# Extending the unsplit fp32 opening of a three-layer CIN kernel from three groups to five, with the weight waits adjusted

A Trainium2 kernel in raw Bass, reviewed for correctness before it was run.

## The reference

~~~python
import numpy as np
import jax
import jax.numpy as jnp
def _softmax(x, axis=-1):
    return jax.nn.softmax(x, axis=axis)
def _gelu(x):
    return jax.nn.gelu(x, approximate=True)
def _silu(x):
    return jax.nn.silu(x)
def _sigmoid(x):
    return jax.nn.sigmoid(x)
def _layernorm(x, axis=-1, eps=1e-05):
    m = jnp.mean(x, axis=axis, keepdims=True)
    v = jnp.var(x, axis=axis, keepdims=True)
    return (x - m) / jnp.sqrt(v + eps)
def _scatter_add(tgt, idx, src, axis=0):
    return tgt.at[idx].add(src)
def _segment_sum(src, seg, n):
    return jax.ops.segment_sum(src, seg, n)
kernel_name = 'mk_rec_standalone_d1_rec_r8_cf6735'
def setup_inputs(seed: int=0):
    np.random.seed(seed)
    _w = jnp.asarray
    def _rec_inputs():
        import jax
        import jax.numpy as jnp
        _rk = jax.random.key(seed)
        r_sparse_embed = -0.000928989 + 1.00043 * jax.random.normal(jax.random.fold_in(_rk, 1), (512, 32, 16), jnp.float32)
        return r_sparse_embed
    r_sparse_embed = _rec_inputs()
    def _L0_rec_setup():
        import jax, jax.numpy as jnp
        import numpy as np
        NUM_FIELD = 32
        EMBED_DIM = 16
        BATCH = 256
        def _cin(x0, conv_params, split_flags):
            B, _, D = x0.shape
            x = x0
            results = []
            for (W, b), split in zip(conv_params, split_flags):
                h = x.shape[1]
                z = jnp.einsum('bhd,bmd->bhmd', x, x0).reshape(B, h * x0.shape[1], D)
                xk = jax.nn.relu(jnp.einsum('oc,bcd->bod', W, z) + b[None, :, None])
                if split:
                    half = xk.shape[1] // 2
                    x, xk = (xk[:, :half], xk[:, half:])
                else:
                    x = xk
                results.append(xk)
            return jnp.sum(jnp.concatenate(results, axis=1), axis=2)
        key = jax.random.key(seed)
        ks = jax.random.split(key, 6)
        def xavier(k, shape):
            fan_in, fan_out = (shape[1], shape[0])
            lim = np.sqrt(6.0 / (fan_in + fan_out))
            return jax.random.uniform(k, shape, jnp.float32, -lim, lim)
        sparse_embed = jax.random.normal(ks[0], (BATCH, NUM_FIELD, EMBED_DIM), jnp.float32)
        W1 = xavier(ks[1], (128, NUM_FIELD * 32))
        W2 = xavier(ks[2], (128, NUM_FIELD * 64))
        W3 = xavier(ks[3], (128, NUM_FIELD * 64))
        Wo = jax.random.normal(ks[4], (1, 256), jnp.float32) * np.sqrt(2.0 / (256 + 1))
        return {'sparse_embed': sparse_embed, 'W1': W1, 'b1': jnp.zeros((128,), jnp.float32), 'W2': W2, 'b2': jnp.zeros((128,), jnp.float32), 'W3': W3, 'b3': jnp.zeros((128,), jnp.float32), 'Wo': Wo, 'bo': jnp.zeros((1,), jnp.float32)}
    _L0_rec_all = _L0_rec_setup()
    _L0_rec_in = {k: v for k, v in _L0_rec_all.items() if k in ('W1', 'b1', 'W2', 'b2', 'W3', 'b3', 'Wo', 'bo')}
    del _L0_rec_all
    return {'r_sparse_embed': r_sparse_embed, 'L0_rec_W1': _L0_rec_in['W1'], 'L0_rec_b1': _L0_rec_in['b1'], 'L0_rec_W2': _L0_rec_in['W2'], 'L0_rec_b2': _L0_rec_in['b2'], 'L0_rec_W3': _L0_rec_in['W3'], 'L0_rec_b3': _L0_rec_in['b3'], 'L0_rec_Wo': _L0_rec_in['Wo'], 'L0_rec_bo': _L0_rec_in['bo']}
def reference(r_sparse_embed, L0_rec_W1, L0_rec_b1, L0_rec_W2, L0_rec_b2, L0_rec_W3, L0_rec_b3, L0_rec_Wo, L0_rec_bo):
    import jax
    import jax.numpy as jnp
    def _L0_rec_ref(sparse_embed, W1, b1, W2, b2, W3, b3, Wo, bo):
        import jax, jax.numpy as jnp
        import numpy as np
        NUM_FIELD = 32
        EMBED_DIM = 16
        BATCH = 256
        def _cin(x0, conv_params, split_flags):
            B, _, D = x0.shape
            x = x0
            results = []
            for (W, b), split in zip(conv_params, split_flags):
                h = x.shape[1]
                z = jnp.einsum('bhd,bmd->bhmd', x, x0).reshape(B, h * x0.shape[1], D)
                xk = jax.nn.relu(jnp.einsum('oc,bcd->bod', W, z) + b[None, :, None])
                if split:
                    half = xk.shape[1] // 2
                    x, xk = (xk[:, :half], xk[:, half:])
                else:
                    x = xk
                results.append(xk)
            return jnp.sum(jnp.concatenate(results, axis=1), axis=2)
        pooled = _cin(sparse_embed, [(W1, b1), (W2, b2), (W3, b3)], [True, True, False])
        return pooled @ Wo.T + bo
    y = _L0_rec_ref(r_sparse_embed, L0_rec_W1, L0_rec_b1, L0_rec_W2, L0_rec_b2, L0_rec_W3, L0_rec_b3, L0_rec_Wo, L0_rec_bo)
    return y
_drawn_inputs = setup_inputs
def setup_inputs(seed=0):
    import zlib
    import numpy as np
    out = dict(_drawn_inputs(seed))
    spreads = {'L0_rec_b1': (0.0, 0.1), 'L0_rec_b2': (0.0, 0.1), 'L0_rec_b3': (0.0, 0.1)}
    factors = {}
    for name, (base, spread) in spreads.items():
        noise = np.random.default_rng([zlib.crc32(name.encode()), seed]).standard_normal(out[name].shape)
        drawn = base * np.exp(spread * noise) if base else spread * noise
        out[name] = jnp.asarray(drawn.astype(out[name].dtype))
    for name, factor in factors.items():
        out[name] = (out[name] * factor).astype(out[name].dtype)
    return out
~~~

## The kernel before

This version passed the check below.

~~~python
from contextlib import ExitStack
import concourse.bass as bass
from concourse import mybir
F32 = mybir.dt.float32
F32R = mybir.dt.float32r
ALU = mybir.AluOpType
ACT = mybir.ActivationFunctionType
AX_X = mybir.AxisListType.X
P = 128
Q = 32
D = 16
BATCH = 512
N = BATCH * D
CH = 512
NCHUNK = N // CH
SAMPLES = CH // D
EARLY = BATCH - SAMPLES
HALF = 64
X_HALF = {1: slice(0, HALF), 2: slice(HALF, P)}
RESULTS = {1: slice(HALF, P), 2: slice(0, HALF), 3: slice(0, P)}
GT = 4
RING = 3
SPLIT = {1: (2,), 2: (3, 3, 3, 3), 3: (3, 3, 3, 3)}
BY_DVE = {1: (1,), 2: (1, 0, 1, 0), 3: (1, 0, 1, 0)}
ZX_BANK = {0: 1, 1: 0, 3: 1, 5: 0, 7: 1}
X_TILE = {1: 2, 2: 3, 3: 3}
POOL_TILE = {1: 3, 2: 1, 3: 1}
QUARTER = {1: 1, 2: 0, 3: 0}
ROWS = 2 * Q
PARTS = 3
ZT = 4
GROUPS = {layer: len(s) for layer, s in SPLIT.items()}
PER_ITER = sum(GROUPS.values())
DVE_PER_ITER = sum(n for by_dve in BY_DVE.values() for n in by_dve)
FIRST = {1: 0, 2: GROUPS[1], 3: GROUPS[1] + GROUPS[2]}
NATIVE_GROUPS = 3
NATIVE_CUT = 2
BSLOTS = 3
XSLOTS = 2
NAT1 = GT - SPLIT[1][0]
XT = GT + 2
XQ = GT
XREP = GT + 1
LOOP = (4, NCHUNK - 2)
LAYERS = {1: (2, 1, 3), 2: (3, 1, 2)}
DIRECT = {2: (1, 1), 3: (1, 0)}
HALVED = 3
def tile_places(layer):
    native = [(g, t) for g, s in enumerate(SPLIT[layer]) for t in range(GT - s)]
    split = [(g, t) for g, s in enumerate(SPLIT[layer]) for t in range(GT - s, GT)]
    return native, split
def split_part(layer, part):
    if layer == 1:
        return slice(0, sum(SPLIT[1]))
    middle = sum(SPLIT[layer][:GROUPS[layer] // 2])
    return (slice(0, middle), slice(middle, sum(SPLIT[layer])))[part]
def layers_of(i):
    return [layer for layer in in_order(i) if exists(i - layer + 1)]
def in_order(i):
    return LAYERS.get(i, (1, 2, 3)) if isinstance(i, int) else (1, 2, 3)
def positions(i):
    return [FIRST[layer] + g for layer in in_order(i) for g in range(GROUPS[layer])]
def groups_before(i):
    if isinstance(i, int) and (i < 2 or i > NCHUNK):
        return sum(GROUPS[layer] for k in range(i) for layer in layers_of(k))
    return i * PER_ITER + (sum(GROUPS[layer] for k in range(2) for layer in layers_of(k)) - 2 * PER_ITER)
def dve_tiles_before(i):
    if isinstance(i, int) and (i < 2 or i > NCHUNK):
        return sum(by_dve for k in range(i) for *_, by_dve in dve_tiles(k))
    return i * DVE_PER_ITER + (sum(by_dve for k in range(2) for *_, by_dve in dve_tiles(k)) - 2 * DVE_PER_ITER)
def dve_tiles(i):
    order = [(layer, g) for layer in layers_of(i) for g in range(GROUPS[layer])]
    return [(layer, g, 0 if is_native(groups_before(i) + k) else BY_DVE[layer][g])
            for k, (layer, g) in enumerate(order)]
def groups_through(layer, c):
    i = c + layer - 1
    if isinstance(i, int):
        here = layers_of(i)
        return groups_before(i) + sum(GROUPS[k] for k in here[:here.index(layer) + 1])
    return groups_before(i) + FIRST[layer] + GROUPS[layer]
def is_native(q):
    return isinstance(q, int) and q < NATIVE_GROUPS
def i_is(i, number):
    return isinstance(i, int) and i == number
def exists(chunk):
    return not isinstance(chunk, int) or 0 <= chunk < NCHUNK
def steps(i):
    found, q, e = [], groups_before(i), dve_tiles_before(i)
    for layer, g, by_dve in dve_tiles(i):
        found.append((FIRST[layer] + g, layer, g, q + len(found), e))
        e = e + by_dve
    return found
def parts_of(layer, g):
    by_dve = BY_DVE[layer][g]
    return GT - SPLIT[layer][g], GT + QUARTER[layer] - by_dve, by_dve
def slot_of(i, k):
    return (groups_before(i) + k) % RING if isinstance(i, int) else k % RING
assert groups_before(2) % RING == 0 and PER_ITER % RING == 0
def iterate(engine, body, last):
    for i in range(LOOP[0]):
        body(i)
    with engine.Fori(LOOP[0], LOOP[1]) as i:
        body(i)
    for i in range(LOOP[1], last + 1):
        body(i)
def cin_kernel(nc, xt, pick, w1, w2, w3, cols, bo, out):
    with ExitStack() as ctx:
        def sb(name, shape, dt=F32):
            return ctx.enter_context(nc.sbuf_tensor(name, shape, dt))
        def sem(name):
            return ctx.enter_context(nc.semaphore(name))
        nat = {layer: len(tile_places(layer)[0]) for layer in (1, 2, 3)}
        spl = {layer: len(tile_places(layer)[1]) for layer in (1, 2, 3)}
        w1_sb = sb("w1_sb", [P, 2 * GT + 2, P])
        w_raw = {1: sb("w1_sum", [P, GT * GROUPS[1], P]), 2: sb("w2_raw", [P, GT * GROUPS[2], P]),
                 3: sb("w3_raw", [P, GT * GROUPS[3], P])}
        wh = {layer: sb(f"w{layer}_high", [P, spl[layer], P], F32R) for layer in (1, 2, 3)}
        wl = {layer: sb(f"w{layer}_low", [P, spl[layer], P], F32R) for layer in (1, 2, 3)}
        wq_raw = w1_sb[:, 2 * GT:, :]
        wq = sb("wq", [P, 2, P], F32R)
        cols_sb = sb("cols_sb", [P, 5])
        bo_sb = sb("bo_sb", [1, 1])
        shifted = sb("shifted", [P, XSLOTS * XT * CH])
        b_fac = sb("b_fac", [P, BSLOTS * 8 * CH])
        z = sb("z", [P, RING, ZT, CH])
        zh = sb("zh", [P, RING, PARTS, CH], F32R)
        zl = sb("zl", [P, RING, PARTS, CH], F32R)
        x_out = {layer: sb(f"x{layer}_sb", [P, CH]) for layer in (1, 2)}
        results12 = sb("results12", [P, CH])
        results3 = sb("results3", [P, CH])
        a_rep = {2: sb("a2_rep", [P, 2, CH]), 3: sb("a3_rep", [P, 2, CH])}
        z_fifth = results3
        pick_sb = w_raw[3][0:Q, 0:2 * GT, :]
        pooled12 = sb("pooled12", [P, BATCH + SAMPLES])
        pooled3 = sb("pooled3", [P, BATCH])
        terms = sb("terms", [P, EARLY])
        ones = sb("ones", [P, 1])
        out_sb = sb("out_sb", [1, BATCH])
        def psum(name, shape):
            return ctx.enter_context(nc.psum_tensor(name, shape, F32))
        x_ps = psum("x_ps", [P, CH])
        a_ps = psum("a_ps", [P, 2, CH])
        zx_ps = psum("zx_ps", [P, 2, CH])
        y_ps = {layer: psum(f"y{layer}_ps", [P, CH]) for layer in (1, 2, 3)}
        w1_loaded = sem("w1_loaded")
        w1_rest_loaded = sem("w1_rest_loaded")
        w_loaded = {2: (sem("w2_loaded"), sem("w2_rest_loaded")),
                    3: (sem("w3_loaded"), sem("w3_rest_loaded"))}
        cols_loaded = sem("cols_loaded")
        bo_loaded = sem("bo_loaded")
        w1_summed = sem("w1_summed")
        w1_rest_summed = sem("w1_rest_summed")
        w_rounded = {layer: sem(f"w{layer}_rounded") for layer in (1, 2, 3)}
        w_split = {layer: sem(f"w{layer}_split") for layer in (1, 2, 3)}
        wq_rounded = sem("wq_rounded")
        wq_made = sem("wq_made")
        x0_loaded = sem("x0_loaded")
        x_loaded = sem("x_loaded")
        fields_loaded = sem("fields_loaded")
        pick_loaded = sem("pick_loaded")
        b0_picked = sem("b0_picked")
        b0_made = sem("b0_made")
        b_half_loaded = {c: (sem(f"b{c}_loaded"), sem(f"b{c}_rest_loaded")) for c in range(1, HALVED)}
        b_loaded = sem("b_loaded")
        x_in_psum = sem("x_in_psum")
        a_spread = {2: (sem("a2_0_spread"), sem("a2_1_spread")),
                    3: (sem("a3_0_spread"), sem("a3_1_spread"))}
        a_in_psum = {2: (sem("a2_0_in_psum"), sem("a2_1_in_psum")),
                     3: (sem("a3_0_in_psum"), sem("a3_1_in_psum"))}
        z_native_ready = sem("z_native_ready")
        z_ready = sem("z_ready")
        zh_ready = sem("zh_ready")
        zl_ready = sem("zl_ready")
        zx_ready = sem("zx_ready")
        zxh_ready = sem("zxh_ready")
        zxl_ready = sem("zxl_ready")
        pick_banks = (zx_ps[:, 0, :], zx_ps[:, 1, :], x_ps[:], y_ps[3][:])
        z_fifth_ready = sem("z_fifth_ready")
        group_used = sem("group_used")
        x_ready = {layer: sem(f"x{layer}_ready") for layer in (1, 2)}
        results_ready = {layer: sem(f"results{layer}_ready") for layer in (1, 2, 3)}
        pooled12_done = sem("pooled12_done")
        pooled3_done = sem("pooled3_done")
        zeros_set = sem("zeros_set")
        ones_set = sem("ones_set")
        terms_made = sem("terms_made")
        last_begun = sem("last_begun")
        out_summed = sem("out_summed")
        out_ready = sem("out_ready")
        out_stored = sem("out_stored")
        LAST = (NCHUNK - 1) * ROWS * CH
        X_DMAS, B_DMAS, A_DMAS = 8, 4, (2, 3)
        def bank(layer, c):
            return y_ps[2] if layer == 3 and i_is(c, NCHUNK - 1) else y_ps[layer]
        block = ctx.enter_context(nc.Block())
        @block.sync
        def _(sp):
            def rows_of(c, first, partitions, tiles):
                run = bass.AP(xt.tensor, first * CH, partitions + tiles[:-1] + [[1, LAST + tiles[-1][1]]])
                n = bass.ds(c * (ROWS * CH), tiles[-1][1])
                return run[:, n] if len(tiles) == 1 else run[:, :, n]
            def load_x(c):
                if not isinstance(c, int) or c > 1:
                    sp.wait_ge(x_loaded, (c - 1) * (16 * X_DMAS))
                place = (c % XSLOTS) * (XT * CH)
                loaded = x0_loaded if i_is(c, 0) else x_loaded
                for r in range(P // Q):
                    sp.dma_start(shifted[Q * r:Q * r + Q, bass.ds(place, GT * CH)],
                                 rows_of(c, GT * r, [[CH, Q]], [[1, GT * CH]])).then_inc(loaded, 16)
                    if r > 0 or not i_is(c, 0):
                        load_ends(c, r, place, loaded)
            def load_ends(c, r, place, loaded):
                ends = shifted[Q * r:Q * r + Q, bass.ds(place + XQ * CH, 2 * CH)].rearrange("p (t n) -> p t n", t=2)
                sp.dma_start(ends, rows_of(c, Q // 2, [[CH, Q]], [[Q // 2 * CH, 2], [1, CH]])).then_inc(loaded, 16)
            def load_b(c, parts=None):
                if not isinstance(c, int) or c > HALVED:
                    sp.wait_ge(b_loaded, (c - HALVED) * (16 * B_DMAS))
                if not isinstance(c, int) or c >= BSLOTS:
                    sp.wait_ge(z_native_ready, groups_before(c))
                for j, end, loaded in parts or ((0, 8, b_loaded),):
                    size = (end - j) * CH
                    dst = b_fac[:, bass.ds((c % BSLOTS) * (8 * CH) + j * CH, size)]
                    for m in range(4):
                        sp.dma_start(dst[Q * m:Q * m + Q], rows_of(c, 8 * m + j, [[0, Q]], [[1, size]])
                                     ).then_inc(loaded, 16)
            def spread(layer, c, halves=(0, 1)):
                sp.wait_ge(x_ready[layer], c + 1)
                top = X_HALF[layer].start
                for k, to, rows, count in ((0, 0, 0, 2), (0, 2, 0, 2), (1, 1, 0, 2), (1, 3, 0, 1), (1, 0, 1, 1)):
                    if k in halves:
                        sp.dma_start(a_rep[layer + 1][Q * to:Q * (to + count), k, :],
                                     x_out[layer][top + Q * rows:top + Q * (rows + count), :]
                                     ).then_inc(a_spread[layer + 1][k], 16)
            def load_w(layer, w, part):
                middle = nat[layer] + split_part(layer, 0).stop
                tiles = slice(0, middle) if part == 0 else slice(middle, GT * GROUPS[layer])
                sp.dma_start(w_raw[layer][:, tiles, :], w[:, tiles, :]).then_inc(w_loaded[layer][part], 16)
            def load_b_half(c, j):
                load_b(c, ((4 * j, 4 * j + 4, b_half_loaded[c][j]),))
            load_ends(0, 0, 0, fields_loaded)
            sp.dma_start(pick_sb, pick).then_inc(pick_loaded, 16)
            load_x(0)
            sp.dma_start(w1_sb[:, 0:2 * NAT1], w1[:, 0:2 * NAT1]).then_inc(w1_loaded, 16)
            sp.dma_start(w1_sb[:, 2 * NAT1:], w1[:, 2 * NAT1:]).then_inc(w1_rest_loaded, 16)
            sp.dma_start(cols_sb[:], cols).then_inc(cols_loaded, 16)
            load_w(2, w2, 0)
            load_w(2, w2, 1)
            load_x(1)
            sp.wait_ge(b0_picked, 2 * GT)
            load_w(3, w3, 0)
            load_w(3, w3, 1)
            sp.wait_ge(x_ready[1], 1)
            load_x(2)
            load_b_half(1, 0)
            load_b_half(1, 1)
            spread(2, 0, (1,))
            load_b_half(2, 0)
            spread(1, 1)
            load_b_half(2, 1)
            load_x(3)
            sp.dma_start(bo_sb[:], bo).then_inc(bo_loaded, 16)
            def body(i):
                if i_is(i, 0) or i_is(i, 1):
                    return
                if exists(i):
                    spread(1, i)
                if exists(i + 2):
                    load_x(i + 2)
                if exists(i - 1):
                    spread(2, i - 1)
                if exists(i + 1):
                    load_b(i + 1)
            iterate(sp, body, NCHUNK)
            sp.wait_ge(out_ready, 2)
            sp.dma_start(out.rearrange("b o -> o b"), out_sb[:]).then_inc(out_stored, 16)
            sp.wait_ge(out_stored, 16)
        @block.scalar
        def _(act):
            def x_to_psum(c):
                act.wait_ge(x_loaded, c * (16 * X_DMAS))
                nc.scalar.activation(x_ps[:], shifted[:, bass.ds((c % XSLOTS) * (XT * CH) + XREP * CH, CH)], ACT.Copy
                                     ).then_inc(x_in_psum, 1)
            def a_to_psum(layer, half, c):
                if isinstance(c, int) and c < DIRECT[layer][half]:
                    act.wait_ge(x_ready[layer - 1], c + 1)
                    top = X_HALF[layer - 1].start
                    size = (HALF, Q)[half]
                    for to, row in (((0, 0), (HALF, 0)), ((Q, 0), (2 * Q, Q), (3 * Q, 0), (0, Q)))[half]:
                        copy = nc.scalar.activation(a_ps[to:to + size, half, :],
                                                    x_out[layer - 1][top + row:top + row + size, :], ACT.Copy)
                    copy.then_inc(a_in_psum[layer][half], 1)
                    return
                act.wait_ge(a_spread[layer][half], (c + 1 - DIRECT[layer][half]) * (16 * A_DMAS[half]))
                nc.scalar.activation(a_ps[:, half, :], a_rep[layer][:, half, :], ACT.Copy
                                     ).then_inc(a_in_psum[layer][half], 1)
            def x_to_sbuf(layer, c):
                act.wait_ge(group_used, groups_through(layer, c))
                if i_is(c, 0) and layer == 1:
                    act.wait_ge(cols_loaded, 16)
                x = X_HALF[layer]
                for half in range(2):
                    if isinstance(c, int) and 0 < c <= DIRECT[layer + 1][half]:
                        act.wait_ge(a_in_psum[layer + 1][half], c)
                nc.scalar.activation(x_out[layer][x, :], bank(layer, c)[x, :], ACT.Relu,
                                     bias=cols_sb[x, layer - 1:layer]).then_inc(x_ready[layer], 1)
            def results_to_sbuf(layer, c):
                results, rows = (results12, results12, results3)[layer - 1], RESULTS[layer]
                if layer == 2:
                    act.wait_ge(pooled12_done, c + 1)
                elif not isinstance(c, int) or c > 0:
                    act.wait_ge(pooled12_done if layer == 1 else pooled3_done, c)
                nc.scalar.activation(results[rows, :], bank(layer, c)[rows, :], ACT.Relu,
                                     bias=cols_sb[rows, layer - 1:layer]).then_inc(results_ready[layer], 1)
            def y_to_sbuf(layer, c):
                if layer < 3:
                    x_to_sbuf(layer, c)
                else:
                    act.wait_ge(group_used, groups_through(layer, c))
                results_to_sbuf(layer, c)
            def b_from_psum(half):
                for j in range(GT * half, GT * half + GT):
                    act.wait_ge(b0_picked, j + 1)
                    nc.scalar.activation(b_fac[:, j * CH:(j + 1) * CH], pick_banks[j % GT], ACT.Copy
                                         ).then_inc(b0_made, 1)
            def round_w(layer, part):
                if layer > 1:
                    act.wait_ge(w_loaded[layer][part], 16)
                tiles = split_part(layer, part)
                nc.scalar.activation(wh[layer][:, tiles, :], w_raw[layer][:, nat[layer]:, :][:, tiles, :], ACT.Copy
                                     ).then_inc(w_rounded[layer], 1)
            b_from_psum(0)
            act.wait_ge(w1_rest_summed, 1)
            nc.scalar.activation(wq[:], wq_raw, ACT.Copy).then_inc(wq_rounded, 1)
            round_w(1, 0)
            round_w(2, 0)
            round_w(2, 1)
            def body(i):
                here = {step[0]: (step, k) for k, step in enumerate(steps(i))}
                for pos in positions(i):
                    if pos in here and not is_native(here[pos][0][3]):
                        (pos, layer, g, q, e), k = here[pos]
                        slot, (native, end, by_dve) = slot_of(i, k), parts_of(layer, g)
                        act.wait_ge(z_ready, q + 1)
                        nc.scalar.activation(zh[:, slot, 0:end - native, :], z[:, slot, native:end, :], ACT.Copy
                                             ).then_inc(zh_ready, 1)
                        if by_dve:
                            act.wait_ge(zx_ready, e + 1)
                            nc.scalar.activation(zh[:, slot, end - native, :], zx_ps[:, ZX_BANK[pos], :], ACT.Copy
                                                 ).then_inc(zxh_ready, 1)
                    if i_is(i, 0):
                        if pos == 0:
                            x_to_sbuf(1, 0)
                            a_to_psum(2, 0, 0)
                            b_from_psum(1)
                            a_to_psum(2, 1, 0)
                            results_to_sbuf(1, 0)
                        continue
                    if i_is(i, 1):
                        if pos == 3:
                            round_w(3, 0)
                        if pos == 4:
                            x_to_psum(1)
                            round_w(3, 1)
                        if pos == 0:
                            x_to_sbuf(2, 0)
                            a_to_psum(3, 0, 0)
                        continue
                    if i_is(i, 2):
                        if pos == 6:
                            a_to_psum(3, 1, 0)
                            results_to_sbuf(2, 0)
                            y_to_sbuf(1, 1)
                        if pos == 7:
                            a_to_psum(2, 0, 1)
                            x_to_psum(2)
                        if pos == 0:
                            a_to_psum(2, 1, 1)
                        if pos == 2:
                            y_to_sbuf(1, 2)
                        if pos == 4:
                            a_to_psum(2, 0, 2)
                            x_to_psum(3)
                        continue
                    if pos == 0 and i_is(i, NCHUNK):
                        act.wait_ge(z_native_ready, groups_before(i))
                    if pos == 0 and exists(i - 1):
                        a_to_psum(2, 1, i - 1)
                    if pos == 1 and i_is(i, 3):
                        y_to_sbuf(2, 1)
                    if pos == 3 and exists(i - 2):
                        a_to_psum(3, 0, i - 2)
                    if pos == 5 and exists(i - 2):
                        a_to_psum(3, 1, i - 2)
                    if pos == (6 if i_is(i, NCHUNK + 1) else 3) and exists(i - 3):
                        y_to_sbuf(3, i - 3)
                    if pos == 4 and exists(i):
                        y_to_sbuf(1, i)
                    if pos == 5 and exists(i + 1):
                        x_to_psum(i + 1)
                    if pos == 7 and exists(i):
                        a_to_psum(2, 0, i)
                    if pos == (6 if i_is(i, NCHUNK) else 7) and exists(i - 1):
                        y_to_sbuf(2, i - 1)
            iterate(act, body, NCHUNK + 2)
        @block.gpsimd
        def _(pool):
            nc.gpsimd.memset(ones[:], 1.0).then_inc(ones_set, 1)
            nc.gpsimd.memset(pooled3[:], 0.0).then_inc(zeros_set, 1)
            pool.wait_ge(w1_rest_loaded, 16)
            nc.gpsimd.tensor_tensor(w_raw[1][:, NAT1:, :], w1_sb[:, 2 * NAT1:GT + NAT1, :],
                                    w1_sb[:, GT + NAT1:2 * GT, :], ALU.add).then_inc(w1_rest_summed, 1)
            def split_w(layer, part):
                pool.wait_ge(w_rounded[layer], part + 1)
                tiles = split_part(layer, part)
                nc.gpsimd.tensor_tensor(wl[layer][:, tiles, :], w_raw[layer][:, nat[layer]:, :][:, tiles, :],
                                        wh[layer][:, tiles, :].bitcast(F32), ALU.subtract).then_inc(w_split[layer], 1)
            split_w(2, 0)
            split_w(2, 1)
            def body(i):
                for k, (pos, layer, g, q, e) in enumerate(steps(i)):
                    if is_native(q):
                        continue
                    if i_is(i, 1) and pos == 4:
                        split_w(3, 0)
                    if i_is(i, 2) and pos == 5:
                        split_w(3, 1)
                    slot, (native, end, by_dve) = slot_of(i, k), parts_of(layer, g)
                    pool.wait_ge(zh_ready, q - NATIVE_GROUPS + 1)
                    nc.gpsimd.tensor_tensor(zl[:, slot, 0:end - native, :], z[:, slot, native:end, :],
                                            zh[:, slot, 0:end - native, :].bitcast(F32), ALU.subtract
                                            ).then_inc(zl_ready, 1)
            iterate(pool, body, NCHUNK + 1)
        @block.vector
        def _(dve):
            def pool_dims(results, pooled, rows, block):
                return nc.vector.tensor_reduce(pooled[rows, bass.ds(block * SAMPLES, SAMPLES)],
                                               results[rows, :].rearrange("p (b d) -> p b d", d=D),
                                               AX_X, ALU.add)
            def pool12(i):
                if exists(i):
                    dve.wait_ge(results_ready[1], i + 1)
                if exists(i - 1):
                    dve.wait_ge(results_ready[2], i)
                rows = RESULTS[1] if i_is(i, 0) else RESULTS[2] if i_is(i, NCHUNK) else slice(0, P)
                pool_dims(results12, pooled12, rows, i).then_inc(pooled12_done, 1)
            def early_samples():
                dve.wait_ge(cols_loaded, 16)
                dve.wait_ge(pooled3_done, NCHUNK - 1)
                nc.vector.tensor_scalar(terms[:], pooled3[:, 0:EARLY], cols_sb[:, 4:5], None, ALU.mult
                                        ).then_inc(terms_made, 1)
                dve.wait_ge(pooled12_done, NCHUNK + 1)
                dve.wait_ge(terms_made, 1)
                for rows, first in ((RESULTS[1], 0), (RESULTS[2], SAMPLES)):
                    nc.vector.scalar_tensor_tensor(terms[rows, :], pooled12[rows, first:first + EARLY],
                                                   cols_sb[rows, 3:4], terms[rows, :], ALU.mult, ALU.add
                                                   ).then_inc(terms_made, 1)
            def pool3(c):
                dve.wait_ge(results_ready[3], c + 1)
                pool_dims(results3, pooled3, RESULTS[3], c).then_inc(pooled3_done, 1)
            def multiply(dst, factor, others):
                return nc.vector.tensor_tensor(dst, factor.unsqueeze(1).to_broadcast(list(dst.shape)), others,
                                               ALU.mult)
            def product(i, step, k):
                pos, layer, g, q, e = step
                c, slot, (native, end, by_dve) = i - (layer - 1), slot_of(i, k), parts_of(layer, g)
                if layer == 1:
                    others = shifted[:, bass.ds((c % XSLOTS) * (XT * CH), XT * CH)
                                     ].rearrange("p (t n) -> p t n", t=XT)
                    if is_native(q):
                        factor = others[:, XREP, :]
                        dve.wait_ge(fields_loaded, 16)
                        dve.wait_ge(x0_loaded, 16 * (X_DMAS - 1))
                    else:
                        factor = x_ps[:]
                        dve.wait_ge(x_in_psum, c)
                        dve.wait_ge(x_loaded, c * (16 * X_DMAS))
                else:
                    half, j = divmod(g, GROUPS[layer] // 2)
                    others = b_fac[:, bass.ds((c % BSLOTS) * (8 * CH) + GT * j * CH, GT * CH)
                                   ].rearrange("p (j n) -> p j n", j=GT)
                    if layer == 2 and i_is(c, 0):
                        dve.wait_ge(b0_made, GT * (j + 1))
                    elif layer == 2 and isinstance(c, int) and c < HALVED:
                        dve.wait_ge(b_half_loaded[c][j], 16 * B_DMAS)
                    elif layer == 2 and g == 0:
                        dve.wait_ge(b_loaded, (c - HALVED + 1) * (16 * B_DMAS))
                    factor = a_ps[:, half, :]
                    dve.wait_ge(a_in_psum[layer][half], c + 1)
                if not isinstance(q, int) or q >= RING:
                    dve.wait_ge(group_used, q - (RING - 1))
                if is_native(q):
                    multiply(z[:, slot, 0:NATIVE_CUT, :], factor, others[:, 0:NATIVE_CUT, :]
                             ).then_inc(z_native_ready, 1)
                    if i_is(i, 0):
                        dve.wait_ge(w1_loaded, 16)
                        nc.vector.tensor_tensor(w_raw[1][:, 0:NAT1, :], w1_sb[:, 0:NAT1, :],
                                                w1_sb[:, NAT1:2 * NAT1, :], ALU.add).then_inc(w1_summed, 1)
                    multiply(z[:, slot, NATIVE_CUT:, :], factor, others[:, NATIVE_CUT:GT, :]).then_inc(z_ready, 1)
                    if layer == 1:
                        multiply(z_fifth[:].unsqueeze(1), factor, others[:, XQ:XQ + 1, :]).then_inc(z_fifth_ready, 1)
                    return
                pool = POOL_TILE[layer] if by_dve else native
                multiply(z[:, slot, native:end, :], factor, others[:, pool:pool + end - native, :]).then_inc(z_ready, 1)
                if by_dve:
                    done = e - 1 if pos == 1 else e
                    if not isinstance(e, int) or done > 0:
                        dve.wait_ge(zxl_ready, done)
                    bank = ZX_BANK[pos]
                    multiply(zx_ps[:, bank:bank + 1, :], factor, others[:, X_TILE[layer]:X_TILE[layer] + 1, :]
                             ).then_inc(zx_ready, 1)
                multiply(z[:, slot, 0:native, :], factor, others[:, 0:native, :]).then_inc(z_native_ready, 1)
            def subtract(i, step, k):
                pos, layer, g, q, e = step
                slot, (native, end, by_dve) = slot_of(i, k), parts_of(layer, g)
                dve.wait_ge(zxh_ready, e + 1)
                nc.vector.tensor_tensor(zl[:, slot, end - native, :], zx_ps[:, ZX_BANK[pos], :],
                                        zh[:, slot, end - native, :].bitcast(F32), ALU.subtract
                                        ).then_inc(zxl_ready, 1)
            def body(i):
                here = {s[0]: (s, k) for k, s in enumerate(steps(i))}
                before = None
                for pos in positions(i):
                    if pos in here:
                        product(i, *here[pos])
                    if before in here and before in ZX_BANK and not is_native(here[before][0][3]):
                        subtract(i, *here[before])
                    before = pos
                    if i_is(i, 0):
                        if pos == 0:
                            dve.wait_ge(wq_rounded, 1)
                            nc.vector.tensor_tensor(wq[Q:2 * Q, 0, :], wq_raw[Q:2 * Q, 0, :],
                                                    wq[Q:2 * Q, 0, :].bitcast(F32), ALU.subtract).then_inc(wq_made, 1)
                            dve.wait_ge(w_rounded[1], 1)
                            nc.vector.tensor_tensor(wl[1][:], w_raw[1][:, nat[1]:, :], wh[1][:].bitcast(F32),
                                                    ALU.subtract).then_inc(w_split[1], 1)
                        continue
                    if i_is(i, 1):
                        if pos == 4:
                            pool12(0)
                        if pos == 0:
                            subtract(i, *here[0])
                            break
                        continue
                    if i_is(i, 2):
                        if pos == 8:
                            pool12(1)
                        continue
                    if pos == (4 if i_is(i, 3) else 1) and exists(i - 2):
                        pool12(i - 1)
                    if pos == (7 if i_is(i, NCHUNK + 1) else 5) and exists(i - 3):
                        pool3(i - 3)
                    if pos == 8 and i_is(i, NCHUNK + 1):
                        early_samples()
            iterate(dve, body, NCHUNK + 2)
            dve.wait_ge(out_summed, 1)
            dve.wait_ge(bo_loaded, 16)
            nc.vector.tensor_scalar(out_sb[:, 0:EARLY], y_ps[1][0:1, 0:EARLY], bo_sb[0:1, 0:1], None, ALU.add
                                    ).then_inc(out_ready, 1)
            dve.wait_ge(out_summed, 2)
            nc.vector.tensor_scalar(out_sb[:, EARLY:], y_ps[3][0:1, 0:SAMPLES], bo_sb[0:1, 0:1], None, ALU.add
                                    ).then_inc(out_ready, 1)
        @block.tensor
        def _(pe):
            def dot(column, rows, part, first, start=False, stop=False):
                return nc.tensor.matmul(y_ps[3][0:1, 0:SAMPLES], cols_sb[rows, column:column + 1],
                                        part[rows, first:first + SAMPLES], start=start, stop=stop)
            def pick_b(half):
                for j in range(GT * half, GT * half + GT):
                    if half:
                        pe.wait_ge(b0_made, j - GT + 1)
                    nc.tensor.matmul(pick_banks[j % GT], pick_sb[:, j, :], shifted[0:Q, XREP * CH:(XREP + 1) * CH],
                                     start=True, stop=True).then_inc(b0_picked, 1)
            pe.wait_ge(zeros_set, 1)
            for _ in range(2):
                nc.tensor.matmul(y_ps[2][:], pooled3[:, 0:P], pooled3[:], start=True, stop=True)
            pe.wait_ge(fields_loaded, 16)
            pe.wait_ge(pick_loaded, 16)
            pick_b(0)
            def body(i):
                if i_is(i, 1):
                    pick_b(1)
                for k, (pos, layer, g, q, e) in enumerate(steps(i)):
                    c, slot, (native, end, by_dve) = i - (layer - 1), slot_of(i, k), parts_of(layer, g)
                    y = bank(layer, c)[:]
                    if g == 0 and layer == 3 and i_is(c, NCHUNK - 1):
                        pe.wait_ge(results_ready[2], NCHUNK)
                    elif g == 0 and (not isinstance(c, int) or c > 0):
                        pe.wait_ge(results_ready[layer], c)
                    natives, splits = tile_places(layer)
                    if is_native(q):
                        if layer == 1:
                            pe.wait_ge(w1_summed, 1)
                        else:
                            pe.wait_ge(w_loaded[layer][0], 16)
                        pe.wait_ge(z_native_ready, q + 1)
                        for t in range(GT):
                            if t == NATIVE_CUT:
                                if layer == 1:
                                    pe.wait_ge(w1_rest_summed, 1)
                                pe.wait_ge(z_ready, q + 1)
                            weights = w_raw[layer][:, (natives + splits).index((g, t)), :]
                            mm = nc.tensor.matmul(y, weights, z[:, slot, t, :], start=(g == 0 and t == 0), stop=False)
                        if layer == 1:
                            pe.wait_ge(z_fifth_ready, c + 1)
                            mm = nc.tensor.matmul(y, wq_raw[:, 1, :], z_fifth[:], start=False, stop=True)
                        mm.then_inc(group_used, 1)
                        continue
                    if i_is(i, 1) and layer == 1:
                        pe.wait_ge(w_split[1], 1)
                        pe.wait_ge(wq_made, 1)
                    if layer == 2 and i_is(i, 1) and g == 2:
                        pe.wait_ge(w_split[2], 2)
                    if layer == 3 and i_is(i, 2) and g in (0, 2):
                        pe.wait_ge(w_split[3], g // 2 + 1)
                    by_pool = end - native - QUARTER[layer]
                    pool = POOL_TILE[layer] if by_dve else native
                    places = [(t, splits.index((g, pool + t))) for t in range(by_pool)]
                    x_part = end - native
                    x_weights = splits.index((g, X_TILE[layer])) if by_dve else None
                    pe.wait_ge(zh_ready, q - NATIVE_GROUPS + 1)
                    for t, w in places:
                        nc.tensor.matmul(y, wh[layer][:, w, :], zh[:, slot, t, :],
                                         start=(g == 0 and t == 0), stop=False)
                        nc.tensor.matmul(y, wl[layer][:, w, :], zh[:, slot, t, :], start=False, stop=False)
                    if layer == 1:
                        nc.tensor.matmul(y, wq[:, 0, :], zh[:, slot, by_pool, :], start=False, stop=False)
                    if by_dve:
                        pe.wait_ge(zxh_ready, e + 1)
                        for weights in (wh, wl):
                            nc.tensor.matmul(y, weights[layer][:, x_weights, :], zh[:, slot, x_part, :],
                                             start=False, stop=False)
                    pe.wait_ge(z_native_ready, q + 1)
                    for t in range(native):
                        nc.tensor.matmul(y, w_raw[layer][:, natives.index((g, t)), :], z[:, slot, t, :],
                                         start=False, stop=False)
                    last = g == GROUPS[layer] - 1
                    pe.wait_ge(zl_ready, q - NATIVE_GROUPS + 1)
                    for t, w in places:
                        end_here = last and not by_dve and not QUARTER[layer] and t == by_pool - 1
                        mm = nc.tensor.matmul(y, wh[layer][:, w, :], zl[:, slot, t, :], start=False, stop=end_here)
                    if layer == 1:
                        mm = nc.tensor.matmul(y, wq[:, 1, :], zl[:, slot, by_pool, :], start=False,
                                              stop=(last and not by_dve))
                    if by_dve:
                        pe.wait_ge(zxl_ready, e + 1)
                        mm = nc.tensor.matmul(y, wh[layer][:, x_weights, :], zl[:, slot, x_part, :],
                                              start=False, stop=last)
                    mm.then_inc(group_used, 1)
            iterate(pe, body, NCHUNK + 1)
            pe.wait_ge(pooled12_done, NCHUNK + 1)
            pe.wait_ge(results_ready[3], NCHUNK - 1)
            dot(3, RESULTS[1], pooled12, EARLY, start=True).then_inc(last_begun, 1)
            pe.wait_ge(ones_set, 1)
            pe.wait_ge(terms_made, 3)
            nc.tensor.matmul(y_ps[1][0:1, 0:EARLY], ones[:], terms[:], start=True, stop=True).then_inc(out_summed, 1)
            pe.wait_ge(last_begun, 1)
            dot(3, RESULTS[2], pooled12, EARLY + SAMPLES)
            pe.wait_ge(pooled3_done, NCHUNK)
            dot(4, RESULTS[3], pooled3, EARLY, stop=True).then_inc(out_summed, 1)
def tiles_on_host(w, layer):
    native, split = tile_places(layer)
    return w[:, [g * GT + t for g, t in native + split], :]
def kernel(r_sparse_embed, L0_rec_W1, L0_rec_b1, L0_rec_W2, L0_rec_b2, L0_rec_W3, L0_rec_b3,
           L0_rec_Wo, L0_rec_bo):
    import numpy as np
    import concourse.bacc as bacc
    from concourse.bass_utils import run_bass_kernel_spmd as run
    x = np.asarray(r_sparse_embed).reshape(NCHUNK, SAMPLES, Q, D).transpose(0, 2, 1, 3).reshape(NCHUNK, Q, CH)
    roll = np.r_[HALF:P, 0:HALF]
    W1 = np.asarray(L0_rec_W1).reshape(P, Q, Q)
    h = np.arange(Q)[None, :, None]
    shift = (np.arange(4)[None, None, :] + 4 * np.arange(4)[:, None, None])
    w1a = W1[:, h, (h + shift) % Q].transpose(1, 2, 3, 0).reshape(P, 4, P)
    w1b = W1[:, (h + shift) % Q, h].transpose(1, 2, 3, 0).reshape(P, 4, P)
    k = np.arange(Q)
    w1q = np.stack([np.tile(W1[:, k, (k + Q // 2) % Q].T, (4, 1))] * 2, axis=1)
    w1b[:Q, 0], w1q[2 * Q:, 0], w1q[Q:, 1] = 0, 0, 0
    def blocks(W, layer):
        w = np.asarray(W).reshape(P, 2, Q, 4, 8).transpose(3, 2, 1, 4, 0)
        w = np.stack([w[m][:, ::-1] if m % 2 else w[m] for m in range(4)])
        return tiles_on_host(w.reshape(P, 16, P), layer)
    Wo = np.asarray(L0_rec_Wo)[0]
    arrays = {
        "xt": np.concatenate([x, x], axis=1),
        "pick": np.repeat(np.eye(Q, dtype=x.dtype).reshape(Q, 4, 8).transpose(0, 2, 1), Q, axis=2),
        "w1": np.concatenate([w1a[:, :NAT1], w1b[:, :NAT1], w1a[:, NAT1:], w1b[:, NAT1:], w1q], axis=1),
        "w2": blocks(np.asarray(L0_rec_W2)[roll], 2), "w3": blocks(L0_rec_W3, 3),
        "cols": np.stack([np.asarray(L0_rec_b1), np.asarray(L0_rec_b2)[roll], np.asarray(L0_rec_b3),
                          Wo[:P][roll], Wo[P:]], axis=1),
        "bo": np.asarray(L0_rec_bo).reshape(1, 1),
    }
    arrays = {f"{n}_dram": np.ascontiguousarray(a) for n, a in arrays.items()}
    nc = bacc.Bacc("TRN2", target_bir_lowering=False, num_devices=1)
    args = [nc.dram_tensor(n, a.shape, F32, kind="ExternalInput").ap() for n, a in arrays.items()]
    args.append(nc.dram_tensor("out_dram", (BATCH, 1), F32, kind="ExternalOutput").ap())
    cin_kernel(nc, *args)
    return run(nc, [arrays], core_ids=[0]).results[0]["out_dram"]
~~~

## The change

The first groups of the pipeline run as plain fp32 matmuls on the raw weights and products, so they need no rounding or high/low split. The change raises the number of such groups from three to five, so that the whole of layer 2 on chunk 0 runs this way. The tensor engine's load wait now picks the part of w2 that each group reads. The wait for the split w2 moves to the first layer-2 group that still uses split weights, in iteration 2.

~~~diff
--- before.py
+++ after.py
@@ -32,9 +32,9 @@
 GROUPS = {layer: len(s) for layer, s in SPLIT.items()}
 PER_ITER = sum(GROUPS.values())
 DVE_PER_ITER = sum(n for by_dve in BY_DVE.values() for n in by_dve)
 FIRST = {1: 0, 2: GROUPS[1], 3: GROUPS[1] + GROUPS[2]}
-NATIVE_GROUPS = 3
+NATIVE_GROUPS = 5
 NATIVE_CUT = 2
 BSLOTS = 3
 XSLOTS = 2
 NAT1 = GT - SPLIT[1][0]
@@ -590,9 +590,9 @@
                     if is_native(q):
                         if layer == 1:
                             pe.wait_ge(w1_summed, 1)
                         else:
-                            pe.wait_ge(w_loaded[layer][0], 16)
+                            pe.wait_ge(w_loaded[layer][g // 2], 16)
                         pe.wait_ge(z_native_ready, q + 1)
                         for t in range(GT):
                             if t == NATIVE_CUT:
                                 if layer == 1:
@@ -607,9 +607,9 @@
                         continue
                     if i_is(i, 1) and layer == 1:
                         pe.wait_ge(w_split[1], 1)
                         pe.wait_ge(wq_made, 1)
-                    if layer == 2 and i_is(i, 1) and g == 2:
+                    if layer == 2 and i_is(i, 2) and g == 0:
                         pe.wait_ge(w_split[2], 2)
                     if layer == 3 and i_is(i, 2) and g in (0, 2):
                         pe.wait_ge(w_split[3], g // 2 + 1)
                     by_pool = end - native - QUARTER[layer]
~~~

## The check

The check is the build for the chip, then a run in the instruction-level simulator with its race detector on. The run must end, and the outputs must be finite and agree with the reference within bounds. The ways it can end:

A. it passes
B. a data race: two accesses to the same memory (SBUF, PSUM or DRAM) that nothing orders, a PSUM bank conflict among them
C. a semaphore race: a wait that different increments can meet, or an increment or clear that is not ordered with a wait and can change what the wait sees
D. deadlock or hang: instructions wait on each other for ever, whether the build finds the cycle, the simulator stops, or the run times out
E. NaN or inf turns up in an output or on the way
F. wrong values: finite, but they differ from the reference by more than the check allows
G. a read of memory that was never written or still holds another tile's data, or an access out of bounds
H. the build refuses the kernel: no space, an operand or instruction that the hardware rules do not allow, or a check of the builder such as low-precision accumulation
I. the chip stops the program with an error

## The review, before the run

**Group numbers.** `layers_of(0)` gives layer 1, so q=0. `in_order(1)` is (2,1,3), so layer 2 of chunk 0 takes q=1..4 at positions 1..4, and layer 1 of chunk 1 takes q=5 at position 0. Iteration 2 runs layer 3 of chunk 0 as q=6..9, then layer 1 as q=10 and layer 2 as q=11..14. With `NATIVE_GROUPS = 5`, q=3 and q=4 become native.

**Least trusted: work hung on a position in the GpSimd body.** The loop begins `if is_native(q): continue`, and only after that comes `if i_is(i, 1) and pos == 4: split_w(3, 0)`. At i=1, position 4 is q=4. Before the change q=4 was not native, so the split ran. Now `continue` is taken and `split_w(3, 0)` is never emitted.

At i=2, position 5 is q=6, which is not native, so `split_w(3, 1)` is emitted. Its wait `w_rounded[3] >= 2` is met, because ScalarE still runs `round_w(3, 0)` and `round_w(3, 1)`: its native test guards only the rounding of z. The total on `w_split[3]` is therefore 1.

TensorE waits on `w_split[3], g // 2 + 1` at layer 3, i=2, for g in (0, 2).
- At g=0 the wait for 1 is met by the wrong half. The matmuls then read `wl[3]` tiles from 0:6, which nothing has written and which hold NaN in the simulator.
- At g=2 (q=8) the wait is for 2 and no increment remains, so TensorE stops for good.
- `group_used` stays at 8. VectorE's q=11 needs `group_used >= 9`, and ScalarE's `y_to_sbuf(3, 0)` needs 10. The output store, which waits for `out_ready >= 2`, is never reached.

The NaN reaches only `y_ps[3]`, whose evacuation is behind that unreachable wait. If the simulator objects to non-finite or unwritten operands at each instruction, it stops at q=6. Otherwise the failure seen is the hang at q=8.

**Missing stop.** Native matmuls use `stop=False`, and only layer 1 closes its group, through `z_fifth`. Layer 2 of chunk 0 is now wholly native, so its accumulation on `y_ps[2]` never gets a stop. The Trainium skill's PSUM page says the last-matmul flag has no observable effect on hardware, so the values are right. A simulator check on open groups is a smaller risk.

**Checked and sound.**
- w2 load: part 0 covers raw tiles 0:10 and part 1 covers 10:16. Groups 2 and 3 use split tiles 6..11, which are raw tiles 10..15, so `w_loaded[layer][g // 2]` is right.
- w2 split: it is now first read at q=11, behind the moved wait for 2. GpSimd makes both halves before its loop.
- z ring: q=3 waits for `group_used >= 1` and q=4 for 2. Both slots are free by then.
- `z_ready` and `z_native_ready`: one increment each per group, native or not, so the q+1 waits hold.
- `zh_ready` and `zl_ready`: counted from `NATIVE_GROUPS` by producers and consumers alike, so q=5 waits for 1.
- VectorE tile count: `dve_tiles` gives 0 for native groups, so q=5 has e=0 and iteration 2 starts at e=1. The symbolic formula follows the same sum.
- `zx_ps`: its first VectorE write is now at q=5, after `b0_made >= 8`, so the pick banks have been drained.
- VectorE's subtract after position 3 is skipped by its `is_native` test, and `pool12(0)` still runs at position 4.
- Numerics: two more groups in full fp32 cannot lose accuracy.

ScalarE and VectorE keep their position-bound side work outside the native test. GpSimd does not, and nothing else fills the low half of layer 3's first six tiles.

Chances: A 2%, B 3%, C 2%, D 45%, E 20%, F 2%, G 22%, H 3%, I 1%.

Forecast: D

## The result

The version failed with a data race.

~~~text
RaceCondition: Single-core race (core 0)
WRITE(x_ps) without proper synchronization with prior op READ(x_ps) which is Activation instruction #14, but this WRITE is only synchronized with Activation instructions through #9.
Prior Instruction I-403 : ACT Activation wait:S[b0_picked]>=7 out=[dt.float32@b_fac_set+3072:[[12288, 128], [1, 512]]] in=[dt.float32@x_ps_set:[[512, 128], [1, 512]], 0, 1, 0] func=ActivationFunctionType.Copy  update:S[b0_made]++1
Current Instruction I-415 : ACT Activation wait:S[x_loaded]>=128 out=[dt.float32@x_ps_set:[[512, 128], [1, 512]]] in=[dt.float32@shifted_set+5632:[[6144, 128], [1, 512]], 0, 1, 0] func=ActivationFunctionType.Copy  update:S[x_in_psum]++1
~~~

## The repair

A later version passed the same check. Against the failing version:

~~~diff
--- before.py
+++ after.py
@@ -359,6 +359,7 @@
                         if pos == 3:
                             round_w(3, 0)
                         if pos == 4:
+                            act.wait_ge(b0_made, 2 * GT)
                             x_to_psum(1)
                             round_w(3, 1)
                         if pos == 0:
@@ -418,12 +419,11 @@
             split_w(2, 1)
             def body(i):
                 for k, (pos, layer, g, q, e) in enumerate(steps(i)):
-                    if is_native(q):
-                        continue
                     if i_is(i, 1) and pos == 4:
                         split_w(3, 0)
-                    if i_is(i, 2) and pos == 5:
                         split_w(3, 1)
+                    if is_native(q):
+                        continue
                     slot, (native, end, by_dve) = slot_of(i, k), parts_of(layer, g)
                     pool.wait_ge(zh_ready, q - NATIVE_GROUPS + 1)
                     nc.gpsimd.tensor_tensor(zl[:, slot, 0:end - native, :], z[:, slot, native:end, :],
@@ -599,7 +599,8 @@
                                     pe.wait_ge(w1_rest_summed, 1)
                                 pe.wait_ge(z_ready, q + 1)
                             weights = w_raw[layer][:, (natives + splits).index((g, t)), :]
-                            mm = nc.tensor.matmul(y, weights, z[:, slot, t, :], start=(g == 0 and t == 0), stop=False)
+                            mm = nc.tensor.matmul(y, weights, z[:, slot, t, :], start=(g == 0 and t == 0),
+                                                  stop=(layer == 2 and g == GROUPS[2] - 1 and t == GT - 1))
                         if layer == 1:
                             pe.wait_ge(z_fifth_ready, c + 1)
                             mm = nc.tensor.matmul(y, wq_raw[:, 1, :], z_fifth[:], start=False, stop=True)
~~~

## Which parts matter

Each of these was run through the same check:

- only the part of the repair at lines 421 to 426 (from `if is_native(q):`) of the failing version: failed with a data race, as before
- only the part of the repair at lines 602 to 602 (from `mm = nc.tensor.matmul(y, weights, z[:, slot, t, :], start=(g == 0 and `) of the failing version: failed with a data race, as before
- the repair without its part at lines 362 to 362 (from `x_to_psum(1)`) of the failing version: failed with a data race, as before
- the repair without its part at lines 421 to 426 (from `if is_native(q):`) of the failing version: read memory that it had not written, or went out of bounds ("RuntimeError: Attempt to read data for sbuf tensor w3_low (id: 15) accessed memory that's uninitialized")

## Why

**The fault.** `NATIVE_GROUPS = 5` makes q=3 and q=4 native. In the ScalarE body that removes more than the rounding of z: the skipped block also held `act.wait_ge(z_ready, q + 1)`, and a later ScalarE write to `x_ps` relied on that wait.

`x_ps` has two uses. It is the third pick bank in `pick_banks = (zx_ps[:, 0, :], zx_ps[:, 1, :], x_ps[:], y_ps[3][:])`, and `x_to_psum(1)` overwrites it in iteration 1 at position 4.

**Counting the ScalarE activations from 1.**
- #1 to #4: `b_from_psum(0)`.
- #5: `wq`.
- #6 to #8: `round_w(1, 0)`, `round_w(2, 0)`, `round_w(2, 1)`.
- #9: `x_to_sbuf(1, 0)`.
- #10 and #11: `a_to_psum(2, 0, 0)`, two direct copies.
- #12 to #15: `b_from_psum(1)`, j=4 to 7. The j=6 copy is #14. It waits for `b0_picked` 7 and reads `pick_banks[2]`, which is the tool's I-403.
- #16 to #19: `a_to_psum(2, 1, 0)`.
- #20: `results_to_sbuf(1, 0)`.
- #21: `round_w(3, 0)`.
- #22: `x_to_psum(1)`, the tool's I-415.

**Why only through #9.** The direct `a_to_psum` copies wait on `x_ready[1]`, which #9 increments. The other waits reach no further. `b0_picked` comes from `pick_b(1)`, which waits for `b0_made` of at most 4, so it covers #4. The w3 load is issued after `b0_picked` 8, which rests on the same waits. `x_loaded` carries nothing later. The detector does not accept ScalarE's program order as ordering here.

**Why the earlier version passed.** There, ScalarE waited for `z_ready` 4 at position 3 (q=3). VectorE makes that increment after its q=2 product, where g=1 gives j=1 and `dve.wait_ge(b0_made, GT * (j + 1))` is a wait for 8. `z_ready` 4 therefore covered ScalarE at least through #15. With q=3 and q=4 native, neither that wait nor the one of q=4 is emitted.

**The repair.** `act.wait_ge(b0_made, 2 * GT)` before `x_to_psum(1)` restores the edge. Eight increments mean that #15 has completed, and the tool names #14. This orders the read before the write and does not merely silence the check. All eight increments come earlier on ScalarE, so the wait cannot block for ever. The repair without this part raced as before, while the repair without the GpSimd part got past the race.

**A second fault behind it.** In the GpSimd body `if is_native(q): continue` stood ahead of the position-4 hook, so `split_w(3, 0)` was lost once q=4 became native. `split_w(3, 1)` was still emitted at q=6 and raised `w_split[3]` to 1. By the code, that increment meets TensorE's first layer-3 wait, and the matmuls behind it read from tiles 0:6 of `wl[3]`. The repair without lines 421 to 426 failed on unwritten `w3_low`. Putting the test after both splits cures this. That part alone still raced, so it does not cure the reported race.

**The stop flag.** The part at line 602 closes the layer-2 group, which is now wholly native. Alone it left the race. The repair without it was not run, so whether the check needs it is not settled. Also not run are the added wait alone, and keeping `split_w(3, 1)` at its old place.

## On a chip

Harm from the reported race is unlikely but not excluded: both accesses are on ScalarE, which the Trainium skill's TensorE page calls strict FIFO, and by the code seven activations lie between them, but nothing shown measures a write after a read on that engine. The lost `split_w(3, 0)` would do harm on a chip: by the code TensorE multiplies by unwritten low weights at q=6 and then waits at q=8 for a second `w_split[3]` increment that nothing makes.

## The review in hindsight

The review found a real fault, the lost `split_w(3, 0)`, but not the one reported first. It gave B 3%.

One step is right about `zx_ps` but stops short: "its first VectorE write is now at q=5, after `b0_made >= 8`, so the pick banks have been drained." That closes the two `zx_ps` banks only. `pick_banks` also names `x_ps[:]` and `y_ps[3][:]`, and the next writer of `x_ps` is ScalarE, which does not take VectorE's `b0_made` wait.

The other is "ScalarE and VectorE keep their position-bound side work outside the native test." The sentence is true, but that the work is still emitted was taken as enough. The guarded ScalarE block also contained `act.wait_ge(z_ready, q + 1)`. Listing the ScalarE waits from the read of `x_ps` in `b_from_psum(1)` up to `x_to_psum(1)` would have left only `x_ready[1]`, `b0_picked`, `w_loaded[3]` and `x_loaded`, none of which covers `b_from_psum(1)`.

Between D and G, the review itself wrote that a per-instruction check of unwritten operands would stop at q=6. The review took unwritten memory to hold NaN in the simulator, and the run without the GpSimd part stopped on `w3_low`. With the race absent, G was the better choice over the hang.

## What to carry to other kernels

When a change makes a branch skip work, list the waits in the skipped block as well as its instructions, and find every later access on that engine that depended on them. For a PSUM bank with two uses, check each view of it, and look for a wait before the next write that covers the last read, even when both are on one engine, because this race detector did not accept ScalarE's program order. Check also that side work hung on a loop position does not sit behind an early `continue` that the change causes to be taken: a partial count can let a wait through to memory that was never written.
